# A change to a kernel

A Trainium2 kernel in raw Bass. Each change is traced through the code before it is run; then its result is given, and at the end why.

## The inputs

From the reference program:

~~~python
kernel_name = 'mk_conv_attn_hybrid_d4_conv_nhwc256_r4_5ef033'
~~~

The reference program's inputs, by name, type and shape:

~~~text
x: float32 [2, 16, 16, 64]
L0_conv_W_lk: float32 [64, 64]
L0_conv_W_rk: float32 [64, 64]
L0_conv_W_lv: float32 [64, 64]
L0_conv_W_rv: float32 [64, 64]
L0_conv_W_out: float32 [64, 64]
L0_conv_ln_agg_g: float32 [64]
L0_conv_ln_agg_b: float32 [64]
L0_conv_W1: float32 [64, 128]
L0_conv_b1: float32 [128]
L0_conv_W2: float32 [128, 64]
L0_conv_b2: float32 [64]
L0_conv_ln2_g: float32 [64]
L0_conv_ln2_b: float32 [64]
L1_conv_Wq: float32 [64, 64]
L1_conv_q_bias: float32 [64]
L1_conv_Wk: float32 [64, 64]
L1_conv_Wv: float32 [64, 64]
L1_conv_v_bias: float32 [64]
L1_conv_Wo: float32 [64, 64]
L1_conv_bo: float32 [64]
L2_attn_Wq: float32 [64, 512]
L2_attn_Wk: float32 [64, 512]
L2_attn_Wv: float32 [64, 512]
L2_attn_Wu: float32 [512, 64]
L2_attn_bu: float32 [64]
L2_ffn_Wr: float32 [64, 8]
L2_ffn_br: float32 [8]
L2_ffn_ln_g: float32 [8, 64]
L2_ffn_ln_b: float32 [8, 64]
L2_ffn_W1: float32 [8, 64, 256]
L2_ffn_b1: float32 [8, 256]
L2_ffn_W2: float32 [8, 256, 64]
L2_ffn_b2: float32 [8, 64]
L3_attn_norm_w: float32 [6, 64]
L3_attn_in_proj_w: float32 [6, 64, 256]
L3_attn_conv_w: float32 [6, 128, 4]
L3_attn_conv_b: float32 [6, 128]
L3_attn_x_proj_w: float32 [6, 128, 48]
L3_attn_dt_proj_w: float32 [6, 16, 128]
L3_attn_dt_proj_b: float32 [6, 128]
L3_attn_A_log: float32 [6, 128, 16]
L3_attn_D: float32 [6, 128]
L3_attn_out_proj_w: float32 [6, 128, 64]
L3_attn_norm_f_w: float32 [64]
L3_ffn_Wr: float32 [64, 8]
L3_ffn_br: float32 [8]
L3_ffn_W1: float32 [8, 64, 128]
L3_ffn_b1: float32 [8, 128]
L3_ffn_W2: float32 [8, 128, 64]
L3_ffn_b2: float32 [8, 64]
L3_ffn_gamma: float32 [64]
L3_ffn_beta: float32 [64]
~~~

## The kernel

This version passes the check below. Parts that the changes do not touch are left out, as marked.

~~~python
from contextlib import ExitStack
import numpy as np
import concourse.bass as bass
from concourse import mybir
F32 = mybir.dt.float32
BF16 = mybir.dt.bfloat16
ALU = mybir.AluOpType
ACT = mybir.ActivationFunctionType
AX = mybir.AxisListType
P = 128
B, GRID, D = 2, 16, 64
N = GRID * GRID
HALF = N // P
NG = HALF * B
H8 = 8
NE = 8
HID2 = 256
NL, DI, DS, RANK = 6, 128, 16, 16
SG = 4
NSG = DS // SG
UNITS = NL * B
EPS = 1e-5
CAPACITY = 80.0
LOG1P = np.polynomial.Polynomial(
    np.polynomial.chebyshev.Chebyshev.interpolate(
        lambda u: np.log1p(u) / np.maximum(u, 1e-300), 8, domain=[0, 1]).convert(
        kind=np.polynomial.Polynomial).coef)
def quadratics():
    roots = LOG1P.roots()
    upper = sorted((r for r in roots if r.imag > 0), key=lambda r: r.real)
    k2 = float(LOG1P.coef[-1]) ** (1.0 / len(upper))
    k = k2 ** 0.5
    return [(k, -k * r.real, k2 * r.imag ** 2) for r in upper]
class Columns:
    def __init__(self, blocks):
        self.at, self.size = {}, 0
        for name, n in blocks:
            self.at[name] = (self.size, n)
            self.size += n
    def of(self, tensor, name, rows=P):
        a, n = self.at[name]
        return tensor[0:rows, a:a + n]
CONST = Columns([("ident", P), ("heads", P), ("pairs", P), ("rope", 4 * N),
# ... lines 44 to 49 left out
WM = Columns([("inu", P), ("cw", 2 * P), ("inz", P), ("xp", 112), ("dtw", P), ("out", D),
              ("alog", DS), ("cb", 1), ("dtb", 1), ("d", 1), ("norm", 1)])
ROWS = Columns([(n, D) for n in ("agg_g", "agg_b", "b2", "ln2_g", "ln2_b", "vb", "bo", "bu", "normf",
                                 "gamma", "beta")] + [("br2", NE), ("br3", NE)])
def hybrid(nc, x, const, w0, w1, w2, w3, w5, wm, rows, out):
    ctx = ExitStack()
    with ctx:
        def sb(name, shape, dt=F32):
            return ctx.enter_context(nc.sbuf_tensor(name, shape, dt))
        spill = nc.dram_tensor("spill", (B, DS + SG, N), F32, kind="Internal").ap()
        sems = {}
        def sem(name):
            if name not in sems:
                sems[name] = ctx.enter_context(nc.semaphore(name))
            return sems[name]
        cst = sb("cst", [P, CONST.size])
        w0t, w1t, w2t = sb("w0t", [P, W0.size]), sb("w1t", [P, W1.size]), sb("w2t", [P, W2.size])
        w3t, w5t = sb("w3t", [P, W3.size]), sb("w5t", [P, W5.size])
        wmt = [sb(f"wmt{k}", [P, WM.size]) for k in range(2)]
        rowt = sb("rowt", [P, ROWS.size])
        X = sb("X", [P, HALF, B, D])
        Y = sb("Y", [P, HALF, B, D])
        Z = sb("Z", [P, HALF, B, D])
        T2a = sb("T2a", [P, N])
        T2b = sb("T2b", [P, N])
        big = sb("big", [P, 6 * 4096])
        stats = sb("stats", [P, 9, NG, 6])
        mv = sb("mv", [P, 9, NG, 2])
        lnv = sb("lnv", [P, 9, NG])
        rstd = sb("rstd", [P, 9, NG])
        small = sb("small", [P, 512])
        b1e_t = sb("b1e", [P, 2 * NE])
        b1e = b1e_t[:]
        pick_b = sb("pick_b", [P, 32], BF16)
        PS = ctx.enter_context(nc.psum_tensor("PS", [P, 8, 512], F32))
        ident = CONST.of(cst, "ident")
        rope = CONST.of(cst, "rope").rearrange("p (t n) -> p t n", t=4)
        head_mask = lambda i: CONST.of(cst, "heads")[:, 8 * i:8 * i + 1]
        def row(name):
            n = ROWS.at[name][1]
            return ROWS.of(rowt, name).unsqueeze(1).to_broadcast([P, NG, n])
        def groups(tm):
            return tm[:].rearrange("p a b c -> p (a b) c")
        Xg, Yg, Zg = groups(X), groups(Y), groups(Z)
        def half_tm(tm, a):
            return tm[:, a].rearrange("p b c -> p (b c)")
# ... lines 96 to 124 left out
        w2w = big[:, 4096:5120].rearrange("p (b e c) -> p b e c", b=B, e=NE)
        y_bank = (2, 6, 0, 2)
        y_ones, y_b2w = big[0:NE, 5120:5248], small[0:NE, 384:512]
        two = lambda name, shape, dt=F32: [sb(f"{name}{n}", shape, dt) for n in range(2)]
        halves = lambda at, n, inner: [big[:, at + n * t:at + n * (t + 1)].rearrange("p (s n) -> p s n", n=inner)
                                       for t in range(2)]
        bsp = halves(0, (DS - SG) * N, N)
        dbu = big[:, 8192:12288].rearrange("p (g s n) -> p g s n", g=NSG, s=SG)
        hst = halves(12288, SG * N, N) + halves(22528, SG * N, N)
        csp = halves(20480, SG * N, N)
        hc = big[:, 16384:20480].rearrange("p (g s n) -> p g s n", g=NSG, s=SG)
        sp_q = halves(14336, 4 * N, N)
        sg, zs = two("sg", [P, 2, N]), two("zs", [P, N])
        uc, gz, dt, dtu, yg = (two(n, [P, N]) for n in ("uc", "gz", "dt", "dtu", "yg"))
        sp_u, sp_m = two("sp_u", [P, N]), two("sp_m", [P, N])
        ht = two("ht", [P, N + 4])
        hs2 = two("hs2", [P, HALF, P])
        xds, stack = two("xds", [P, N]), two("stack", [P, N], BF16)
        rest = sb("rest", [96, N])
        wcv, alog, amat = two("wcv", [P, 2 * P]), two("alog", [P, DS]), two("amat", [P, DS])
        dmat = two("dmat", [P, P])
        ssq, msq, rms = two("ssq", [P, 2]), two("msq", [P, 2]), two("rms", [P, 2])
        hbias = two("hbias", [P, 1])
        half_t, power_t = sb("half_t", [P, 1]), sb("power_t", [P, 1])
        sqs = sb("sqs", [P, HALF, D])
        eps_t, zero_t, quad_t = sb("eps_t", [P, 1]), sb("zero_t", [P, 1]), sb("quad_t", [P, 4])
        da = [PS[:, 2 * t:2 * t + 2].rearrange("p c (s n) -> p (c s) n", n=N) for t in range(2)]
        BCv = PS[:, 4:6].rearrange("p c (s n) -> p (c s) n", n=N)
        yps, idle_ps = PS[:, 6, 0:N], PS[:, 6, N:2 * N]
        ups, xd = PS[:, 7, 0:N], PS[0:112, 7, 0:N]
        tr, zps, dtp = (PS[:, 7, N:2 * N] for _ in range(3))
        hidp = PS[:, 7, 0:P].rearrange("p (a c) -> p a c", a=HALF)
        def pair_of(bank, c):
            at = bank + 2 * (c // 2)
            return PS[:, at:at + 2, (c % 2) * N:(c % 2 + 1) * N]
        def layer_loaded(eng, i, s):
            eng.wait_ge(sem(f"ld_wm{(s // 2) % 2}"), i * 16 + 16 * (s // 4 + 1))
        block = ctx.enter_context(nc.Block())
        @block.sync
        def _(sp):
            xin = x.rearrange("b (a r) c d -> (r c) a b d", a=HALF)
            for a in range(HALF):
                sp.dma_start(X[:, a], xin[:, a]).then_inc(sem("ld_x"), 16)
            nid = CONST.at["rope"][0]
            sp.dma_start(cst[:, 0:nid], const[:, 0:nid]).then_inc(sem("ld_ident"), 16)
            sp.dma_start(w0t[:], w0).then_inc(sem("ld_w0"), 16)
            sp.dma_start(rowt[:], rows.partition_broadcast(P)).then_inc(sem("ld_rows"), 16)
            sp.dma_start(cst[:, nid:], const[:, nid:]).then_inc(sem("ld_const"), 16)
            sp.dma_start(w1t[:], w1).then_inc(sem("ld_w1"), 16)
            sp.dma_start(w2t[:], w2).then_inc(sem("ld_w2"), 16)
            sp.dma_start(w3t[:], w3).then_inc(sem("ld_w3"), 16)
            for k in range(2):
                sp.dma_start(wmt[k][:], wm[k]).then_inc(sem(f"ld_wm{k}"), 16)
            sp.dma_start(w5t[:], w5).then_inc(sem("ld_w5"), 16)
            for u in range(UNITS):
                n, b = u // 2 + 1, u % 2
                if b == 1 and 2 <= n < NL:
                    sp.wait_ge(sem("m_hid"), 2 * n - 2)
                    sp.dma_start(wmt[n % 2][:], wm[n]).then_inc(sem(f"ld_wm{n % 2}"), 16)
                sp.wait_ge(sem("m_xds"), u + 1)
                sp.dma_start(spill[b], xds[b][SG:DS + 2 * SG, :]).then_inc(sem("st_B"), 16)
                sp.wait_ge(sem("st_B"), 16 * (u + 1))
                for g in range(1, NSG):
                    rows_of = spill[b, SG * (g - 1):SG * g].rearrange("s n -> (s n)")
                    sp.dma_start(bsp[b][:, SG * (g - 1):SG * g].rearrange("p s n -> p (s n)"),
                                 rows_of.partition_broadcast(P)).then_inc(sem(f"ld_B{b}{g}"), 16)
                rows_of = spill[b, DS:DS + SG].rearrange("s n -> (s n)")
                sp.dma_start(csp[b][:].rearrange("p s n -> p (s n)"),
                             rows_of.partition_broadcast(P)).then_inc(sem(f"ld_C{b}"), 16)
            sp.wait_ge(sem("result"), 1)
            oview = out.rearrange("b (a r) c d -> (r c) a b d", a=HALF)
            for a in range(HALF):
                sp.dma_start(oview[:, a], Z[:, a]).then_inc(sem("stored"), 16)
            sp.wait_ge(sem("stored"), 16 * HALF)
        @block.tensor
        def _(pe):
            def to_T2(src, dst, ready, count, done):
                pe.wait_ge(sem(ready), count)
                for a in range(HALF):
                    last = pe.transpose(dst[:, a * P:(a + 1) * P], half_tm(src, a), ident)
                last.then_inc(sem(done), 1)
            def by_batch(dst, weights, src):
                for b in range(B):
                    r = slice(64 * b, 64 * b + 64)
                    last = pe.matmul(dst(b), weights(r), src[r], start=True, stop=True)
                return last
            pe.wait_ge(sem("ld_x"), 16 * HALF)
            to_T2(X, PS[:, 0, 0:N], "ld_ident", 16, "turned")
            pe.wait_ge(sem("ld_w0"), 16)
            pe.wait_ge(sem("turned_sb"), 1)
            for t, name in enumerate(("lk", "rk", "lv", "rv")):
                last = pe.matmul(PS[:, 1 + t // 2, (t % 2) * N:(t % 2 + 1) * N], W0.of(w0t, name), T2a[:],
                                 start=True, stop=True)
# ... lines 218 to 258 left out
            pe.wait_ge(sem("ld_w1"), 16)
            for t, name in enumerate(("q", "qs", "k", "ks")):
                last = pe.matmul(PS[:, t // 2, (t % 2) * N:(t % 2 + 1) * N], W1.of(w1t, name), T2a[:],
                                 start=True, stop=True)
# ... lines 263 to 268 left out
            def attention(base, score_ops, value_ops):
                n = B * H8
                for i in range(-2, n + 1):
# ... lines 272 to 275 left out
                    if 0 <= i < n:
# ... lines 277 to 283 left out
                        last.then_inc(sem("h_t"), 1)
                    if i >= 2 and i % 2 == 0:
                        pe.wait_ge(sem("h_pT"), base + i)
                        value_ops(i - 2).then_inc(sem("h_av"), 1)
            def r_scores(i):
                if i == 0:
                    pe.wait_ge(sem("r_rope"), 2)
                pe.wait_ge(sem("r_qm"), i + 1)
                for a in range(2):
                    last = pe.matmul(PS[:, i % 2, a * N:(a + 1) * N], qm[:, i, a * P:(a + 1) * P], roped[:, 1],
                                     start=True, stop=True)
                return last
            def r_values(i):
                b, h = divmod(i, H8)
                g, j = 2 * b + h // 4, 32 * (h % 4)
                if i == 0:
                    pe.wait_ge(sem("r_vs"), 3)
                for m in range(2):
                    for t in range(2):
                        last = pe.matmul(PS[j + 32 * t:j + 32 * t + 32, 4 + g // 2, (g % 2) * N:(g % 2 + 1) * N],
                                         vpad[:, m, b, h + t], probsT[:, i % 4 + t, m], start=(m == 0), stop=(m == 1))
                return last
# ... lines 306 to 317 left out
            pe.wait_ge(sem("ld_w2"), 16)
            for t, name in enumerate(("q", "k")):
                for c in range(4):
                    last = by_batch(lambda b: pair_of(4 * t, c)[:, b],
# ... lines 322 to 330 left out
            def a_scores(i):
                b, h = divmod(i, H8)
                c = h // 2
                if i == 0:
                    pe.wait_ge(sem("a_k"), 4)
                    pe.wait_ge(sem("a_vs"), NG)
                for a in range(2):
                    last = pe.matmul(PS[:, i % 2, a * N:(a + 1) * N], qz[:, c, h % 2, b, a * P:(a + 1) * P],
                                     kT[:, c, b], start=True, stop=True)
                return last
            def a_values(i):
                b, h = divmod(i, H8)
                for m in range(2):
                    for t in range(2):
                        last = pe.matmul(PS[64 * t:64 * t + 64, 4 + h // 2, b * N:(b + 1) * N],
                                         v2[:, m, b, (h + t) * D:(h + t + 1) * D],
                                         probsT[:, i % 4 + t, m], start=(m == 0), stop=(m == 1))
                return last
# ... lines 349 to 369 left out
            for e in range(2 * NE):
                if e >= 4 and e % 2 == 0:
                    pe.wait_ge(sem("x_gelu"), e - 2)
                last = by_batch(lambda b: pair_of(4, e % 4)[:, b], lambda r: w1g[r, e * P:(e + 1) * P], T2b)
# ... lines 374 to 406 left out
            def prep_transpose(u, k, b):
                pe.wait_ge(sem("m_hs"), u + 1)
                for a in range(HALF):
                    last = pe.transpose(tr[:, a * P:(a + 1) * P], hs2[b][:, a], ident)
                last.then_inc(sem("m_tr"), 1)
            def prep_in(u, k, b, layers):
                pe.wait_ge(sem("m_ht"), u * 2 + 2)
                pe.wait_ge(sem("m_wc"), layers)
                pe.matmul(ups, wcv[k][:, 0:P], ht[b][:, 3:3 + N], start=True, stop=False)
                pe.matmul(ups, wcv[k][:, P:2 * P], ht[b][:, 1:1 + N], start=False, stop=True)
                pe.matmul(zps, WM.of(wmt[k], "inz", 64), ht[b][0:64, 3:3 + N], start=True, stop=True)\
                    .then_inc(sem("m_zp"), 1)
            def prep_x(u, k, b):
                pe.wait_ge(sem("m_uc"), u + 1)
                pe.wait_ge(sem("m_zs"), u + 1)
                pe.matmul(xd, WM.of(wmt[k], "xp"), uc[b][:], start=True, stop=True).then_inc(sem("m_xd"), 1)
            def prep_dt(u, k, b):
                pe.wait_ge(sem("m_xds"), u + 1)
                pe.matmul(dtp, WM.of(wmt[k], "dtw")[96:112], xds[b][96:112], start=True, stop=True).then_inc(sem("m_dtp"), 1)
            def spread_b(u, b):
                pe.wait_ge(sem("m_stack"), u + 1)
                for c in range(SG // 2):
                    for s in range(2):
                        col = 2 * c + s
                        last = pe.matmul(PS[:, 4 + c, s * N:(s + 1) * N],
                                         pick_b[0:96, col:col + 1].to_broadcast([96, P]), stack[b][0:96],
                                         start=True, stop=True)
                last.then_inc(sem("m_B"), 1)
            def spread_c(u, b, g):
                for c in range(SG // 2):
                    for s in range(2):
                        col = DS + SG * g + 2 * c + s
                        last = pe.matmul(PS[:, 4 + c, s * N:(s + 1) * N],
                                         pick_b[0:96, col:col + 1].to_broadcast([96, P]), stack[b][0:96],
                                         start=True, stop=True)
                last.then_inc(sem("m_C"), 1)
            def sum_skip(u, k, b):
                pe.matmul(yps, dmat[k][:], uc[b][:], start=True, stop=False)
            def keep_awake(count):
                for _ in range(count):
                    pe.matmul(idle_ps, ident, CONST.of(cst, "rope")[:, 0:N], start=True, stop=True)
            def sum_y(u, b, g):
                if g == 1:
                    pe.wait_ge(sem("m_hc_pool"), u + 1)
                else:
                    pe.wait_ge(sem("m_hc"), u * 3 + max(g, 1))
                for s in range(SG):
                    last = pe.matmul(yps, ident, hc[:, g, s], start=False,
                                     stop=(g == NSG - 1 and s == SG - 1))
                if g == NSG - 1:
                    last.then_inc(sem("m_y"), 1)
            def out_proj(u, k, b):
                pe.wait_ge(sem("m_gate"), u + 1)
                for a in range(HALF):
                    last = pe.matmul(hidp[:, a], yg[b][:, a * P:(a + 1) * P], WM.of(wmt[k], "out"),
                                     start=True, stop=True)
                last.then_inc(sem("m_hid"), 1)
            def pe_step(i, s, first=False, last=False):
# ... lines 465 to 487 left out
                if not last:
                    prep_dt(u + 1, nk, nb)
                pe.wait_ge(sem("m_hc"), u * 3 + 2)
                spread_c(u, b, 3)
# ... lines 492 to 535 left out
        def _(v):
            def ln(j, src, dst, gain=None, shift=None):
                for g in range(NG):
                    v.bn_stats(stats[:, j, g], src[:, g]).then_inc(sem("ln_stats"), 1)
                for g in range(NG):
                    v.wait_ge(sem("ln_stats"), j * NG + g + 1)
                    v.bn_aggr(mv[:, j, g], stats[:, j, g]).then_inc(sem("ln_aggr"), 1)
                v.wait_ge(sem("ln_rstd"), j + 1)
                for g in range(NG):
                    v.tensor_scalar(dst[:, g], src[:, g], mv[:, j, g, 0:1], rstd[:, j, g:g + 1],
                                    ALU.subtract, ALU.mult).then_inc(sem("ln_norm"), 1)
                if gain is not None:
                    v.wait_ge(sem("ld_rows"), 16)
                    v.wait_ge(sem("ln_norm"), (j + 1) * NG)
# ... lines 550 to 553 left out
            def chain(ins):
                steps[0] += 1
                ins.then_inc(sem("v_chain"), 1)
                v.wait_ge(sem("v_chain"), steps[0])
# ... lines 558 to 566 left out
            for c in range(9):
# ... lines 568 to 572 left out
                if c > 0:
# ... lines 574 to 576 left out
                    v.tensor_tensor(strip(shifted, d), PS[:, d].rearrange("p (a q) -> p a q", a=GRID), m,
                                    ALU.subtract).then_inc(sem("e_shift"), 1)
            v.wait_ge(sem("e_exp"), 4)
            v.wait_ge(sem("e_lvrv"), 4)
# ... lines 581 to 611 left out
            chain(v.tensor_tensor(small[:, 4:5], small[:, 2:3], small[:, 2:3], ALU.mult))
            v.tensor_tensor(small[:, 5:6], small[:, 3:4], small[:, 4:5], ALU.subtract).then_inc(sem("g_var"), 1)
            v.wait_ge(sem("g_rstd"), 1)
            v.tensor_scalar(T2a[:], xT, small[:, 2:3], small[:, 7:8], ALU.subtract, ALU.mult)\
                .then_inc(sem("g_x"), 1)
            v.wait_ge(sem("ld_const"), 16)
            bias = ("qb", "qsb")
            for t in range(2):
                v.wait_ge(sem("r_proj"), t + 1)
                for s in range(2):
                    src = PS[:, t, s * N:(s + 1) * N]
                    if t == 0:
                        v.scalar_tensor_tensor(ropet[:, t, s], src, W1.of(w1t, bias[s]), rope[:, 2 * t + s],
                                               ALU.add, ALU.mult).then_inc(sem("r_half"), 1)
                    else:
                        v.tensor_tensor(ropet[:, t, s], src, rope[:, 2 * t + s], ALU.mult)\
                            .then_inc(sem("r_half"), 1)
                v.wait_ge(sem("r_half"), 2 * t + 2)
# ... lines 630 to 684 left out
            def over(ap, n=NG):
                return ap.unsqueeze(2).to_broadcast([P, n, NE])
            def softmax_shift(dst, src, top, n):
                chain(v.tensor_reduce(top, per(src, n), AX.X, ALU.max))
                chain(v.tensor_tensor(per(dst, n), per(src, n), over(top, n), ALU.subtract))
            def top2(mask, p, n, gt, eq):
                sh = [P, n, NE, NE]
                mine = per(p, n).unsqueeze(3).to_broadcast(sh)
                other = per(p, n).unsqueeze(2).to_broadcast(sh)
                view = lambda t: t.rearrange("p (g e j) -> p g e j", g=n, e=NE)
                before = CONST.of(cst, "before").rearrange("p (e j) -> p e j", e=NE).unsqueeze(1).to_broadcast(sh)
                v.tensor_tensor(view(gt), other, mine, ALU.is_gt).then_inc(sem("consts0"), 1)
                chain(v.tensor_tensor(view(eq), other, mine, ALU.is_equal))
                chain(v.tensor_tensor(view(eq), view(eq), before, ALU.mult))
                chain(v.tensor_tensor(gt, gt, eq, ALU.add))
                chain(v.tensor_reduce(mask, view(gt), AX.X, ALU.add))
                chain(v.tensor_scalar(mask, mask, 1.5, None, ALU.is_lt))
# ... lines 702 to 729 left out
            v.wait_ge(sem("x_out"), 1)
            chain(v.tensor_tensor(Xg, Xg, PS[:, 7, 0:NG * D].rearrange("p (g c) -> p g c", g=NG), ALU.add))
            ln(5, Xg, Yg)
            v.wait_ge(sem("ln_norm"), 6 * NG)
            v.memset(PS[:, 0:4].rearrange("p c (s n) -> p (c s) n", n=N)[:, :, 0:1], 0.0).then_inc(sem("consts0"), 1)
            def prep_uc(u, k, b):
                v.wait_ge(sem("m_sig"), u * 2 + 1)
                v.wait_ge(sem("m_zs"), u + 1)
                v.scalar_tensor_tensor(uc[b][:], ups, WM.of(wmt[k], "cb"), sg[b][:, 0], ALU.add, ALU.mult)\
                    .then_inc(sem("m_uc"), 1)
            def gate(u, k, b):
                v.wait_ge(sem("m_y"), u + 1)
                v.wait_ge(sem("m_gz"), u + 1)
                v.tensor_tensor(yg[b][:], yps, gz[b][:], ALU.mult).then_inc(sem("m_gate"), 1)
            def residual(u, b):
                v.wait_ge(sem("m_hid"), u + 1)
                v.tensor_tensor(Y[:, :, b], Y[:, :, b], hidp, ALU.add).then_inc(sem("m_res"), 1)
            def prep_dt(u, b):
                for q in range(4):
                    cq = quadratics()[q][2]
                    v.wait_ge(sem("m_q"), u * 5 + q + 1)
                    if q > 0:
                        v.wait_ge(sem("m_poly"), u * 4 + q)
                    src = sp_u[b][:] if q == 0 else dt[b][:]
                    v.scalar_tensor_tensor(dt[b][:], sp_q[b][:, q], cq, src, ALU.add, ALU.mult)\
                        .then_inc(sem("m_poly"), 1)
                v.wait_ge(sem("m_poly"), u * 4 + 4)
                v.wait_ge(sem("m_q"), u * 5 + 5)
                v.tensor_tensor(dt[b][:], dt[b][:], sp_m[b][:], ALU.add).then_inc(sem("m_dt"), 1)
                v.wait_ge(sem("m_dt"), u + 1)
                v.wait_ge(sem("m_uc"), u + 1)
                v.tensor_tensor(dtu[b][:], dt[b][:], uc[b][:], ALU.mult).then_inc(sem("m_dtu"), 1)
            def v_step(i, s, first=False, last=False):
                u = i * 4 + s
                k, b = (s // 2) % 2, s % 2
                nk, nb = ((s + 1) // 2) % 2, (s + 1) % 2
                pk = ((s - 1) // 2) % 2
                flat = lambda t: t.rearrange("p s n -> p (s n)")
                prep_dt(u, b)
                if not first:
                    gate(u + -1, pk, nb)
                v.wait_ge(sem("m_B"), u + 1)
                v.wait_ge(sem("m_dtu"), u + 1)
                v.tensor_tensor(dbu[:, 0], dtu[b][:].unsqueeze(1).to_broadcast([P, SG, N]), BCv, ALU.mult)\
                    .then_inc(sem("m_dbu0"), 1)
                if not first:
                    residual(u + -1, nb)
                for g in range(NSG):
                    if g == 0:
                        v.wait_ge(sem("m_dbu0"), u + 1)
                    else:
                        v.wait_ge(sem("m_dbu"), u * 3 + g)
                    v.wait_ge(sem("m_da"), u * NSG + g + 1)
                    if g == 1 and not first:
                        v.wait_ge(sem("m_hc_pool"), u)
                    v.tensor_tensor_scan(flat(hst[g][:]), flat(da[g % 2]), flat(dbu[:, g]),
                                         0.0, ALU.mult, ALU.add).then_inc(sem("m_h"), 1)
                    if g == 2 and not last:
                        prep_uc(u + 1, nk, nb)
                    if g != 1:
                        v.wait_ge(sem("m_h"), u * NSG + g + 1)
# ... lines 791 to 864 left out
        def _(act):
            act.preload_act_table_set("natural_log_exp_and_others")
            copy = lambda dst, src, **kw: act.activation(dst, src, ACT.Copy, **kw)
            def root(j):
                act.wait_ge(sem("ln_aggr"), (j + 1) * NG)
                act.activation(lnv[:, j], mv[:, j, :, 1], ACT.Ln, bias=eps_t[:]).then_inc(sem("ln_log"), 1)
                act.wait_ge(sem("ln_log"), j + 1)
                act.activation(rstd[:, j], lnv[:, j], ACT.Exp, scale=-0.5).then_inc(sem("ln_rstd"), 1)
            act.wait_ge(sem("consts"), 1)
            act.wait_ge(sem("e_proj"), 1)
# ... lines 875 to 877 left out
            for c in range(8):
                act.wait_ge(sem("e_shift"), c + 1)
                act.activation(strip(expd, c), strip(shifted, c), ACT.Exp, scale=8.0 ** -0.5)\
                    .then_inc(sem("e_exp"), 1)
            root(0)
# ... lines 883 to 886 left out
            act.wait_ge(sem("g_var"), 1)
            act.activation(small[:, 6:7], small[:, 5:6], ACT.Ln, bias=eps_t[:]).then_inc(sem("g_log"), 1)
            act.wait_ge(sem("g_log"), 1)
            act.activation(small[:, 7:8], small[:, 6:7], ACT.Exp, scale=-0.5).then_inc(sem("g_rstd"), 1)
            def attention(base):
                n = B * H8
                for i in range(n + 1):
                    if i < n:
# ... lines 895 to 897 left out
                        for a in range(2):
                            act.activation(probs[:, i % 2, a], PS[:, i % 2, a * N:(a + 1) * N], ACT.Exp,
                                           bias=rowmax[:, i, a:a + 1], accum_out=rowsum[:, i, a:a + 1])\
                                .then_inc(sem("h_exp"), 1)
# ... lines 902 to 922 left out
            act.wait_ge(sem("x_shift"), 1)
            act.activation(rt(32, 32), rt(0, 32), ACT.Exp).then_inc(sem("x_exp"), 1)
            act.wait_ge(sem("x_b1s"), 1)
            for e in range(2 * NE):
# ... lines 927 to 938 left out
            def prep_norm(u, k, b, ready=None):
                if ready is None:
                    act.wait_ge(sem("m_res"), u + -1)
                else:
                    act.wait_ge(sem(ready[0]), ready[1])
                for a in range(HALF):
                    act.activation(sqs[:, a], Y[:, a, b], ACT.Square, scale=D ** -0.5,
                                   accum_out=ssq[b][:, a:a + 1]).then_inc(sem("m_ssq"), 1)
            def prep_ht(u, k, b):
                act.wait_ge(sem("m_tr"), u + 1)
                for c in range(2):
                    rows_ = slice(64 * c, 64 * c + 64)
                    act.activation(ht[b][rows_, 3 + c:3 + c + N], tr[rows_], ACT.Copy,
                                   scale=WM.of(wmt[k], "norm")[rows_]).then_inc(sem("m_ht"), 1)
            def prep_sig(u, k, b):
                act.wait_ge(sem("m_zp"), u + 1)
                for s, src in enumerate((ups, zps)):
                    act.activation(sg[b][:, s], src, ACT.Tanh, scale=0.5, bias=hbias[k][:] if s == 0 else 0.0)\
                        .then_inc(sem("m_tanh"), 1)
                    if s == 1:
                        act.activation(zs[b][:], zps, ACT.Copy).then_inc(sem("m_zs"), 1)
                    act.wait_ge(sem("m_tanh"), u * 2 + s + 1)
                    act.activation(sg[b][:, s], sg[b][:, s], ACT.Copy, scale=0.5, bias=0.5).then_inc(sem("m_sig"), 1)
            def prep_xd(u, k, b):
                act.wait_ge(sem("m_xd"), u + 1)
                act.activation(xds[b][0:112], xd, ACT.Copy).then_inc(sem("m_xds"), 1)
                act.wait_ge(sem("m_xds"), u + 1)
                act.activation(stack[b][0:96], xds[b][0:96], ACT.Copy).then_inc(sem("m_hi"), 1)
            def prep_softplus(u, k, b):
                act.wait_ge(sem("m_dtp"), u + 1)
                dtb = WM.of(wmt[k], "dtb")
                act.activation(sp_u[b][:], dtp, ACT.Abs, bias=dtb).then_inc(sem("m_abs"), 1)
                act.wait_ge(sem("m_abs"), u + 1)
                act.activation(sp_u[b][:], sp_u[b][:], ACT.Exp, scale=-1.0).then_inc(sem("m_u"), 1)
                act.wait_ge(sem("m_u"), u + 1)
                for q, (kq, bq, _) in enumerate(quadratics()):
                    act.activation(sp_q[b][:, q], sp_u[b][:], ACT.Square, scale=kq, bias=quad_t[:, q:q + 1])\
                        .then_inc(sem("m_q"), 1)
                act.activation(sp_m[b][:], dtp, ACT.Relu, bias=dtb).then_inc(sem("m_q"), 1)
            def decay(u, k, b, g, states=range(SG), behind=True):
                if behind and states[0] == 0:
                    act.wait_ge(sem("m_h"), u * NSG + g + -1)
                for n in states:
                    col = SG * g + n
                    one = act.activation(da[g % 2][:, n, 1:N], dt[b][:, 1:N], ACT.Exp, scale=amat[k][:, col:col + 1])
                    if n == SG - 1:
                        one.then_inc(sem("m_da"), 1)
            def prep_weights(u, k, b):
                if b == 0:
                    act.activation(alog[k][:], WM.of(wmt[k], "alog"), ACT.Exp).then_inc(sem("m_alog"), 1)
            def a_step(i, s, first=False, last=False):
                u = i * 4 + s
                k, b = (s // 2) % 2, s % 2
                nk, nb = ((s + 1) // 2) % 2, (s + 1) % 2
                act.wait_ge(sem("m_dt"), u + 1)
                act.wait_ge(sem("m_a"), i * 2 + s // 2 + 1)
                decay(u, k, b, 0, behind=not first)
                if not last:
                    if nb == 0:
                        layer_loaded(act, i, s + 1)
                    prep_norm(u + 1, nk, nb, ("ln_norm", 6 * NG) if first else None)
                decay(u, k, b, 1, behind=not first)
                if not last:
                    prep_weights(u + 1, nk, nb)
                    prep_ht(u + 1, nk, nb)
                decay(u, k, b, 2)
                if not last:
                    prep_sig(u + 1, nk, nb)
                decay(u, k, b, 3, range(2))
                if not last:
                    prep_xd(u + 1, nk, nb)
                decay(u, k, b, 3, range(2, SG))
                if not last:
                    prep_softplus(u + 1, nk, nb)
            act.wait_ge(sem("ld_wm0"), 16)
            prep_weights(0, 0, 0)
            prep_norm(0, 0, 0, ("ln_norm", 6 * NG))
            prep_ht(0, 0, 0)
            prep_sig(0, 0, 0)
            prep_xd(0, 0, 0)
            prep_softplus(0, 0, 0)
            a_step(0, 0, first=True)
            with act.Fori(0, 2) as i:
                for s in range(1, 5):
                    a_step(i, s)
            for s in range(9, 12):
                a_step(0, s, last=(s == 11))
            act.preload_act_table_set("natural_log_exp_and_others")
            act.wait_ge(sem("n_sum"), 1)
            act.activation(small[:, 4:8], small[:, 0:4], ACT.Ln, scale=1.0 / D, bias=eps_t[:])\
                .then_inc(sem("n_log"), 1)
            act.wait_ge(sem("n_log"), 1)
            act.activation(small[:, 8:12], small[:, 4:8], ACT.Exp, scale=-0.5).then_inc(sem("n_rstd"), 1)
            root(6)
            slg, spr, swt = small[:, 32:48], small[:, 48:64], small[:, 64:80]
            for n, dst in enumerate((spr, spr, swt)):
                act.wait_ge(sem("y_shift"), n + 1)
                act.activation(dst, slg, ACT.Exp).then_inc(sem("y_exp"), 1)
            for e in range(NE):
                act.wait_ge(sem("y_h"), e // 2 + 1)
                act.activation(hid5[:, e], pair_of(y_bank[e // 2], e % 2), ACT.Gelu,
                               bias=W5.of(w5t, "b1")[:, e:e + 1]).then_inc(sem("y_gelu"), 1)
            act.preload_act_table_set("natural_log_exp_and_others")
            root(7)
        @block.gpsimd
        def _(pool):
            for q, (_, bq, _) in enumerate(quadratics()):
                pool.memset(quad_t[:, q:q + 1], bq).then_inc(sem("consts0"), 1)
            pool.memset(zero_t[:], 0.0).then_inc(sem("consts0"), 1)
            pool.memset(half_t[:], 0.5).then_inc(sem("consts0"), 1)
            pool.memset(power_t[:], -0.5).then_inc(sem("consts0"), 1)
            pool.memset(eps_t[:], EPS).then_inc(sem("consts"), 1)
            pool.wait_ge(sem("e_projs"), 2)
            pool.wait_ge(sem("e_lkrk"), 8)
            for c in range(8):
                l = proj[:, 2].rearrange("p (x a) -> p a x", a=GRID)[:, :, 2 * c:2 * c + 2]
                r = proj[:, 3].rearrange("p (a y) -> p a y", a=GRID)
                pool.tensor_tensor(strip(lvrv, c).rearrange("p a (x y) -> p a x y", y=GRID),
                                   l.unsqueeze(3).to_broadcast([P, GRID, 2, GRID]),
                                   r.unsqueeze(2).to_broadcast([P, GRID, 2, GRID]), ALU.mult)\
                    .then_inc(sem("e_lvrv"), 1)
            pool.wait_ge(sem("e_exp"), 8)
            pool.wait_ge(sem("e_lvrv"), 8)
            pool.tensor_tensor(half_of(shifted, 1), half_of(expd, 1), half_of(lvrv, 1), ALU.mult).then_inc(sem("e_ev"), 1)
            for b in range(B):
                pool.memset(ht[b][:], 0.0).then_inc(sem("consts0"), 1)
            pool.memset(qz, 0.0).then_inc(sem("consts0"), 1)
            pool.wait_ge(sem("ld_const"), 16)
            pool.tensor_copy(pick_b[:], CONST.of(cst, "pick")).then_inc(sem("consts0"), 1)
            pool.wait_ge(sem("e_o"), 1)
            pool.memset(vpad, 0.0).then_inc(sem("r_vs"), 1)
# ... lines 1070 to 1073 left out
            for e in range(NE):
                pool.tensor_scalar(w1g[:, e * HID2:(e + 1) * HID2], W3.of(w3t, "w1")[:, e * HID2:(e + 1) * HID2],
                                   W3.of(w3t, "g")[:, e:e + 1], None, ALU.mult).then_inc(sem("x_w1g"), 1)
            def prep_weights(i, s, k):
                layer_loaded(pool, i, s)
                pool.tensor_tensor(hbias[k][:], WM.of(wmt[k], "cb"), half_t[:], ALU.mult).then_inc(sem("consts0"), 1)
                pool.tensor_tensor(wcv[k][:].rearrange("p (t n) -> p t n", t=2),
                                   WM.of(wmt[k], "inu").unsqueeze(1).to_broadcast([P, 2, P]),
                                   WM.of(wmt[k], "cw").rearrange("p (t n) -> p t n", t=2), ALU.mult)\
                    .then_inc(sem("m_wc"), 1)
            def prep_rates(i, s, k):
                pool.wait_ge(sem("m_alog"), i * 2 + s // 2 + 1)
                pool.tensor_tensor(amat[k][:], zero_t[:].to_broadcast([P, DS]), alog[k][:], ALU.subtract)\
                    .then_inc(sem("m_a"), 1)
                pool.tensor_tensor(dmat[k][:], ident, WM.of(wmt[k], "d").to_broadcast([P, P]), ALU.mult)\
                    .then_inc(sem("consts0"), 1)
            def prep_scale(u, b):
                pool.wait_ge(sem("m_ssq"), u * 2 + 2)
                pool.tensor_tensor(msq[b][:], ssq[b][:], eps_t[:].to_broadcast([P, 2]), ALU.add)\
                    .then_inc(sem("m_msq"), 1)
                pool.wait_ge(sem("m_msq"), u + 1)
                pool.tensor_tensor(rms[b][:], msq[b][:], power_t[:].to_broadcast([P, 2]), ALU.pow)\
                    .then_inc(sem("m_rms"), 1)
                pool.wait_ge(sem("m_rms"), u + 1)
                sh = [P, HALF, 2, D]
                pool.tensor_tensor(hs2[b][:].rearrange("p a (c e) -> p a c e", c=2),
                                   Y[:, :, b].unsqueeze(2).to_broadcast(sh),
                                   rms[b][:].unsqueeze(2).unsqueeze(3).to_broadcast(sh), ALU.mult)\
                    .then_inc(sem("m_hs"), 1)
            def prep_gz(u, b):
                pool.wait_ge(sem("m_zs"), u + 1)
                pool.wait_ge(sem("m_sig"), u * 2 + 2)
                pool.tensor_tensor(gz[b][:], zs[b][:], sg[b][:, 1], ALU.mult).then_inc(sem("m_gz"), 1)
            def prep_stack(u, b):
                pool.wait_ge(sem("m_hi"), u + 1)
                pool.wait_ge(sem("m_xds"), u + 1)
                pool.tensor_tensor(rest[:], xds[b][0:96], stack[b][0:96], ALU.subtract).then_inc(sem("m_split"), 1)
                pool.wait_ge(sem("m_split"), u * 3 + 1)
                pool.tensor_tensor(stack[b][32:64], rest[32:64], zero_t[32:64].to_broadcast([32, N]),
                                   ALU.add).then_inc(sem("m_split"), 1)
                pool.wait_ge(sem("m_split"), u * 3 + 2)
                pool.tensor_tensor(stack[b][64:96], rest[64:96], zero_t[64:96].to_broadcast([32, N]),
                                   ALU.add).then_inc(sem("m_split"), 1)
                pool.wait_ge(sem("m_split"), u * 3 + 3)
                pool.tensor_tensor(stack[b][64:96], rest[64:96], stack[b][64:96], ALU.subtract)\
                    .then_inc(sem("m_stack"), 1)
            def drive(i, s, g, first=False):
                u, b = i * 4 + s, s % 2
                if g == 1:
                    pool.wait_ge(sem("m_stack"), u + 1)
                    pool.wait_ge(sem("m_dtu"), u + 1)
                pool.wait_ge(sem(f"ld_B{b}{g}"), i * 32 + 16 * (s // 2 + 1))
                if not first:
                    pool.wait_ge(sem("m_h"), u * NSG + g + 1 - NSG)
                pool.tensor_tensor(dbu[:, g], dtu[b][:].unsqueeze(1).to_broadcast([P, SG, N]),
                                   bsp[b][:, SG * (g - 1):SG * g], ALU.mult).then_inc(sem("m_dbu"), 1)
            def weigh(i, s):
                u, b = i * 4 + s, s % 2
                pool.wait_ge(sem(f"ld_C{b}"), i * 32 + 16 * (s // 2 + 1))
                pool.wait_ge(sem("m_h"), u * NSG + 2)
                pool.tensor_tensor(hc[:, 1], hst[1][:], csp[b][:], ALU.mult).then_inc(sem("m_hc_pool"), 1)
            def p_step(i, s, first=False, last=False):
                u, k, b = i * 4 + s + 1, ((s + 1) // 2) % 2, (s + 1) % 2
                drive(i, s, 1, first)
                if not last:
                    prep_scale(u, b)
                    if b == 0:
                        prep_weights(i, s + 1, k)
                drive(i, s, 2, first)
                drive(i, s, 3, first)
                weigh(i, s)
                if not last:
                    if b == 0:
                        prep_rates(i, s + 1, k)
                    prep_gz(u, b)
                    prep_stack(u, b)
            pool.wait_ge(sem("x_out"), 1)
            prep_weights(0, 0, 0)
            prep_scale(0, 0)
            prep_rates(0, 0, 0)
            prep_gz(0, 0)
            prep_stack(0, 0)
            p_step(0, 0, first=True)
            with pool.Fori(0, 2) as i:
                for s in range(1, 5):
                    p_step(i, s)
            for s in range(9, 12):
                p_step(0, s, last=(s == 11))
def constants():
    c = np.zeros((P, CONST.size), np.float32)
    part = lambda name, rows=P: CONST.of(c, name, rows)
    r = np.arange(P)
    part("ident")[:] = np.eye(P)
    part("heads")[:] = r[:, None] // 8 == r[None, :] // 8
    part("pairs")[:] = 0.5 * (r[:, None] // 2 == r[None, :] // 2)
    inv = 1.0 / 10000.0 ** (np.arange(0, 8, 2) / 8.0)
    ang = np.arange(N)[None, :] * inv[r % 4][:, None]
    cos, sin = np.cos(ang), np.sin(ang) * np.where(r % 8 < 4, -1.0, 1.0)[:, None]
    scale = 8.0 ** -0.5
    part("rope")[:] = np.concatenate([cos * scale, sin * scale, cos, sin], axis=1)
# ... lines 1174 to 1181 left out
def twice(w):
    return np.concatenate([w, w], axis=0)
def diagonal(w):
    z = np.zeros_like(w)
    return np.concatenate([np.concatenate([w, z], 1), np.concatenate([z, w], 1)], 0)
def packed(columns, parts):
    out = np.zeros((P, columns.size), np.float32)
    for name, value in parts.items():
        value = np.asarray(value, np.float32)
        columns.of(out, name, value.shape[0])[:] = value
    return out
def laid_out(i):
# ... lines 1194 to 1218 left out
    for n in range(NL):
# ... lines 1220 to 1224 left out
        dtw[96:112] = m["dt_proj_w"][n]
        layers.append(packed(WM, {
            "inu": twice(m["in_proj_w"][n][:, :DI]), "cw": cw, "inz": m["in_proj_w"][n][:, DI:],
            "xp": np.concatenate([xp[:, RANK:]] * 3 + [xp[:, :RANK]], axis=1), "dtw": dtw,
            "out": m["out_proj_w"][n], "alog": m["A_log"][n], "cb": col(m["conv_b"][n]),
            "dtb": col(m["dt_proj_b"][n]), "d": col(m["D"][n]), "norm": twice(col(m["norm_w"][n]))}))
    rows = np.concatenate([np.asarray(i[n]).reshape(-1) for n in (
# ... lines 1232 to 1234 left out
    return {"x": np.ascontiguousarray(i["x"]), "const": constants(), "w0": w0, "w1": w1, "w2": w2, "w3": w3,
            "w5": w5, "wm": np.stack(layers), "rows": rows}
def kernel(**inputs):
    import concourse.bacc as bacc
    from concourse.bass_utils import run_bass_kernel_spmd
    arrays = laid_out({n: np.asarray(v) for n, v in inputs.items()})
    nc = bacc.Bacc("TRN2", target_bir_lowering=False, num_devices=1)
    args = [nc.dram_tensor("in_" + n, a.shape, F32, kind="ExternalInput").ap() for n, a in arrays.items()]
    out = nc.dram_tensor("out", (B, GRID, GRID, D), F32, kind="ExternalOutput").ap()
    hybrid(nc, *args, out)
    r = run_bass_kernel_spmd(nc, [{"in_" + n: a for n, a in arrays.items()}], core_ids=[0])
    return r.results[0]["out"]
~~~

## The check

Each version is built for the chip and then run in the instruction-level simulator with its race detector on. The run must end, and the outputs must be finite and agree with the reference within bounds. A version can fail by a data race, a semaphore race, a deadlock, NaN or inf, wrong values, a read of memory that it has not written, or a refusal by the build. The simulator fills memory that was never written with NaN and refuses most reads of bytes that still belong to an earlier tile.

## Change 1, to the kernel above

~~~diff
--- before.py
+++ after.py
@@ -140,14 +140,14 @@
         ht = two("ht", [P, N + 4])
         hs2 = two("hs2", [P, HALF, P])
         xds, stack = two("xds", [P, N]), two("stack", [P, N], BF16)
-        rest = sb("rest", [96, N])
+        rest = sb("rest", [64, N])
         wcv, alog, amat = two("wcv", [P, 2 * P]), two("alog", [P, DS]), two("amat", [P, DS])
         dmat = two("dmat", [P, P])
         ssq, msq, rms = two("ssq", [P, 2]), two("msq", [P, 2]), two("rms", [P, 2])
         hbias = two("hbias", [P, 1])
         half_t, power_t = sb("half_t", [P, 1]), sb("power_t", [P, 1])
         sqs = sb("sqs", [P, HALF, D])
-        eps_t, zero_t, quad_t = sb("eps_t", [P, 1]), sb("zero_t", [P, 1]), sb("quad_t", [P, 4])
+        eps_t, zero_t, quad_t = sb("eps_t", [P, 1]), sb("zero_t", [P, 1]), sb("quad_t", [P, 8])
         da = [PS[:, 2 * t:2 * t + 2].rearrange("p c (s n) -> p (c s) n", n=N) for t in range(2)]
         BCv = PS[:, 4:6].rearrange("p c (s n) -> p (c s) n", n=N)
         yps, idle_ps = PS[:, 6, 0:N], PS[:, 6, N:2 * N]
@@ -745,15 +745,18 @@
                 v.wait_ge(sem("m_hid"), u + 1)
                 v.tensor_tensor(Y[:, :, b], Y[:, :, b], hidp, ALU.add).then_inc(sem("m_res"), 1)
             def prep_dt(u, b):
-                for q in range(4):
+                for q in range(2, 4):
                     cq = quadratics()[q][2]
                     v.wait_ge(sem("m_q"), u * 5 + q + 1)
-                    if q > 0:
-                        v.wait_ge(sem("m_poly"), u * 4 + q)
-                    src = sp_u[b][:] if q == 0 else dt[b][:]
+                    if q > 2:
+                        v.wait_ge(sem("m_poly"), u * 3 + 1)
+                    src = sp_u[b][:] if q == 2 else dt[b][:]
                     v.scalar_tensor_tensor(dt[b][:], sp_q[b][:, q], cq, src, ALU.add, ALU.mult)\
                         .then_inc(sem("m_poly"), 1)
-                v.wait_ge(sem("m_poly"), u * 4 + 4)
+                v.wait_ge(sem("m_quartic"), u * 3 + 3)
+                v.wait_ge(sem("m_poly"), u * 3 + 2)
+                v.tensor_tensor(dt[b][:], dt[b][:], sp_q[b][:, 0], ALU.mult).then_inc(sem("m_poly"), 1)
+                v.wait_ge(sem("m_poly"), u * 3 + 3)
                 v.wait_ge(sem("m_q"), u * 5 + 5)
                 v.tensor_tensor(dt[b][:], dt[b][:], sp_m[b][:], ALU.add).then_inc(sem("m_dt"), 1)
                 v.wait_ge(sem("m_dt"), u + 1)
@@ -975,17 +978,18 @@
                     act.activation(sp_q[b][:, q], sp_u[b][:], ACT.Square, scale=kq, bias=quad_t[:, q:q + 1])\
                         .then_inc(sem("m_q"), 1)
                 act.activation(sp_m[b][:], dtp, ACT.Relu, bias=dtb).then_inc(sem("m_q"), 1)
-            def decay(u, k, b, g, states=range(SG), behind=True):
-                if behind and states[0] == 0:
+            def prep_middle(u, b):
+                act.wait_ge(sem("m_rest"), u + 1)
+                act.activation(stack[b][0:64], rest[0:64], ACT.Copy).then_inc(sem("m_mid"), 1)
+            def decay(u, k, b, g, behind=True):
+                if behind:
                     act.wait_ge(sem("m_h"), u * NSG + g + -1)
-                for n in states:
+                for n in range(SG):
                     col = SG * g + n
                     one = act.activation(da[g % 2][:, n, 1:N], dt[b][:, 1:N], ACT.Exp, scale=amat[k][:, col:col + 1])
-                    if n == SG - 1:
-                        one.then_inc(sem("m_da"), 1)
-            def prep_weights(u, k, b):
-                if b == 0:
-                    act.activation(alog[k][:], WM.of(wmt[k], "alog"), ACT.Exp).then_inc(sem("m_alog"), 1)
+                one.then_inc(sem("m_da"), 1)
+            def prep_weights(k):
+                act.activation(alog[k][:], WM.of(wmt[k], "alog"), ACT.Exp).then_inc(sem("m_alog"), 1)
             def a_step(i, s, first=False, last=False):
                 u = i * 4 + s
                 k, b = (s // 2) % 2, s % 2
@@ -999,24 +1003,26 @@
                     prep_norm(u + 1, nk, nb, ("ln_norm", 6 * NG) if first else None)
                 decay(u, k, b, 1, behind=not first)
                 if not last:
-                    prep_weights(u + 1, nk, nb)
                     prep_ht(u + 1, nk, nb)
                 decay(u, k, b, 2)
                 if not last:
                     prep_sig(u + 1, nk, nb)
-                decay(u, k, b, 3, range(2))
+                decay(u, k, b, 3)
                 if not last:
                     prep_xd(u + 1, nk, nb)
-                decay(u, k, b, 3, range(2, SG))
-                if not last:
                     prep_softplus(u + 1, nk, nb)
+                    prep_middle(u + 1, nb)
+                if s in (0, 2, 4):
+                    layer_loaded(act, i, s + 2)
+                    prep_weights(1 - k)
             act.wait_ge(sem("ld_wm0"), 16)
-            prep_weights(0, 0, 0)
+            prep_weights(0)
             prep_norm(0, 0, 0, ("ln_norm", 6 * NG))
             prep_ht(0, 0, 0)
             prep_sig(0, 0, 0)
             prep_xd(0, 0, 0)
             prep_softplus(0, 0, 0)
+            prep_middle(0, 0)
             a_step(0, 0, first=True)
             with act.Fori(0, 2) as i:
                 for s in range(1, 5):
@@ -1042,8 +1048,9 @@
             root(7)
         @block.gpsimd
         def _(pool):
-            for q, (_, bq, _) in enumerate(quadratics()):
+            for q, (_, bq, cq) in enumerate(quadratics()):
                 pool.memset(quad_t[:, q:q + 1], bq).then_inc(sem("consts0"), 1)
+                pool.memset(quad_t[:, 4 + q:5 + q], cq).then_inc(sem("consts0"), 1)
             pool.memset(zero_t[:], 0.0).then_inc(sem("consts0"), 1)
             pool.memset(half_t[:], 0.5).then_inc(sem("consts0"), 1)
             pool.memset(power_t[:], -0.5).then_inc(sem("consts0"), 1)
@@ -1104,19 +1111,24 @@
                 pool.wait_ge(sem("m_zs"), u + 1)
                 pool.wait_ge(sem("m_sig"), u * 2 + 2)
                 pool.tensor_tensor(gz[b][:], zs[b][:], sg[b][:, 1], ALU.mult).then_inc(sem("m_gz"), 1)
-            def prep_stack(u, b):
+            def prep_rest(u, b):
                 pool.wait_ge(sem("m_hi"), u + 1)
                 pool.wait_ge(sem("m_xds"), u + 1)
-                pool.tensor_tensor(rest[:], xds[b][0:96], stack[b][0:96], ALU.subtract).then_inc(sem("m_split"), 1)
-                pool.wait_ge(sem("m_split"), u * 3 + 1)
-                pool.tensor_tensor(stack[b][32:64], rest[32:64], zero_t[32:64].to_broadcast([32, N]),
-                                   ALU.add).then_inc(sem("m_split"), 1)
-                pool.wait_ge(sem("m_split"), u * 3 + 2)
-                pool.tensor_tensor(stack[b][64:96], rest[64:96], zero_t[64:96].to_broadcast([32, N]),
-                                   ALU.add).then_inc(sem("m_split"), 1)
-                pool.wait_ge(sem("m_split"), u * 3 + 3)
-                pool.tensor_tensor(stack[b][64:96], rest[64:96], stack[b][64:96], ALU.subtract)\
+                pool.tensor_tensor(rest[:], xds[b][0:64], stack[b][0:64], ALU.subtract).then_inc(sem("m_rest"), 1)
+            def prep_low(u, b):
+                pool.wait_ge(sem("m_mid"), u + 1)
+                pool.wait_ge(sem("m_quartic"), u * 3 + 3)
+                pool.tensor_tensor(stack[b][32:64], rest[32:64], stack[b][32:64], ALU.subtract)\
                     .then_inc(sem("m_stack"), 1)
+            def prep_quartic(u, b):
+                for q in range(2):
+                    pool.wait_ge(sem("m_q"), u * 5 + q + 1)
+                    if q == 0:
+                        pool.wait_ge(sem("m_rest"), u + 1)
+                    pool.tensor_tensor(sp_q[b][:, q], sp_q[b][:, q], quad_t[:, 4 + q:5 + q].to_broadcast([P, N]),
+                                       ALU.add).then_inc(sem("m_quartic"), 1)
+                pool.wait_ge(sem("m_quartic"), u * 3 + 2)
+                pool.tensor_tensor(sp_q[b][:, 0], sp_q[b][:, 0], sp_q[b][:, 1], ALU.mult).then_inc(sem("m_quartic"), 1)
             def drive(i, s, g, first=False):
                 u, b = i * 4 + s, s % 2
                 if g == 1:
@@ -1137,22 +1149,26 @@
                 drive(i, s, 1, first)
                 if not last:
                     prep_scale(u, b)
-                    if b == 0:
-                        prep_weights(i, s + 1, k)
                 drive(i, s, 2, first)
                 drive(i, s, 3, first)
                 weigh(i, s)
                 if not last:
-                    if b == 0:
-                        prep_rates(i, s + 1, k)
                     prep_gz(u, b)
-                    prep_stack(u, b)
+                    prep_rest(u, b)
+                    prep_quartic(u, b)
+                    prep_low(u, b)
+                if s in (0, 2, 4):
+                    pool.wait_ge(sem("m_stack"), u + 1)
+                    prep_weights(i, s + 2, 1 - k)
+                    prep_rates(i, s + 2, 1 - k)
             pool.wait_ge(sem("x_out"), 1)
             prep_weights(0, 0, 0)
             prep_scale(0, 0)
             prep_rates(0, 0, 0)
             prep_gz(0, 0)
-            prep_stack(0, 0)
+            prep_rest(0, 0)
+            prep_quartic(0, 0)
+            prep_low(0, 0)
             p_step(0, 0, first=True)
             with pool.Fori(0, 2) as i:
                 for s in range(1, 5):
~~~

### Trace

1. Hunks, in order.
 - `rest` goes from 96 to 64 rows; `quad_t` from 4 to 8 columns.
 - DVE `prep_dt` handles only q=2,3, then multiplies by `sp_q[b][:, 0]`. `m_poly` drops to 3 per unit, and there is a wait on the new `m_quartic`.
 - Act gains `prep_middle` (`m_rest` in, `m_mid` out). `decay` is no longer split. `prep_weights(k)` loses its guard.
 - `a_step` does decay 3 whole before `prep_xd`, appends `prep_middle`, and at s in (0,2,4) computes `alog[1-k]`.
 - Pool writes the constants `cq` into columns 4..7.
 - Pool `prep_stack` is replaced by `prep_rest`, `prep_low` and `prep_quartic`; `m_split` is gone.
 - `p_step` moves weights and rates to the end of s in (0,2,4). The prologues follow.

2. Space and shapes. `rest` keeps 1024 bytes per partition and `quad_t` grows by 16 bytes, which is negligible. `rest[:]`, `xds[b][0:64]` and `stack[b][0:64]` agree at 64 rows, and `prep_low` uses rows 32:64 on every operand. Pool touches SBUF only. Columns 4..7 of `quad_t` are written by the memset loop before the first `prep_quartic`. No operand problem appears.

3. Does the new split still sum to B and C? Act `stack[b][0:96]` copies bf16(xds), so all three 32-row thirds hold hi. `rest` = xds − hi on rows 0:64. `prep_middle` overwrites rows 0:64 with bf16(rest), so rows 0:32 are mid and rows 32:64 are mid. `prep_low` makes rows 32:64 rest − mid. Rows 64:96 stay hi. The thirds are now mid, low, hi where they were hi, mid, low. `"xp": np.concatenate([xp[:, RANK:]] * 3` makes the thirds equal before the split, and `spread_b` sums rows 0:96 with one `pick_b` column. The constants for "pick" are left out, but the passing sum already needed equal weights per third. The values therefore keep.

4. Ordering inside the split. `rest` is written after `m_hi` u+1 and `m_xds` u+1. Act overwrites `stack` after `m_rest` u+1, so Pool's read of it is finished. Pool reads the new rows after `m_mid` u+1. PE's wait on `m_stack` u+1 covers Act's rows through Pool's `m_mid` wait, and rows 64:96 through `m_hi`.
 `rest` is a single buffer. Unit u+1's write follows Pool's `m_mid` wait for unit u, and `drive(i, s, 1)` waits on `m_stack` u+1, the completion of `prep_low`, before the next `prep_rest`. The hazard is closed by that line.

5. The polynomial. Before: u·(q0+c0)(q1+c1)(q2+c2)(q3+c3). After: DVE forms u·(q2+c2)(q3+c3), and Pool forms (q0+c0)(q1+c1) in place. LOG1P has degree 8, so there are four pairs. `m_poly` for u=0: q=2 raises it to 1; q=3 waits 1 and raises it to 2; the product waits 2 and raises it to 3; `sp_m` waits 3. For u=5 the waits are 16, 17, 18. `m_quartic` takes +1, +1, a wait for u·3+2, then +1, giving 3 per unit. DVE waits u·3+3. Counts match. The printed code shows no other user of `m_poly` or `m_split`; parts of PE and DVE are left out.

6. Could Pool's in-place `sp_q` collide? Pool waits `m_q` u·5+1 and u·5+2, after Act's squares 0 and 1. DVE reads columns 2 and 3 meanwhile, which are disjoint. The next writer of `sp_q[b]` is `prep_softplus(u+2)` in `a_step` u+1, behind `m_dt` u+2, and DVE's `m_dt` for u is earlier still. Memory: `sp_q` spans 14336..16384 of `big`, between `hst` (to 14336) and `hc` (from 16384). No overlap.

7. Layer numbering of the moved weights. At s=0, Act waits for `layer_loaded(act, 0, 2)`: ld_wm1 ≥ 16, and writes `alog[1]`. Trip i=0, s=2 (unit 2): ld_wm0 ≥ 32, buffer 0, layer 2. s=4 (unit 4): ld_wm1 ≥ 32, layer 3. i=1, s=2: ld_wm0 ≥ 48, layer 4. i=1, s=4: ld_wm1 ≥ 48, layer 5. With the prologue that is six layers. Units 9..11 add none. Pool's k is ((s+1)//2)%2: 0 at s=0, 1 at s=2, 0 at s=4, so 1-k names the same buffer. Pool's `m_alog` waits with s+2 are 2, 3, 4, then 5, 6, matching the increments. `a_step` waits `m_a` at 2 for unit 2 and 3 for unit 5; the counts have reached those.

8. Does waiting for the next layer's load in unit 2n deadlock? Sync loads wm[2] in its u=3 trip after `m_hid` ≥ 2. Before it, sync needs `m_xds` 3, set in `a_step` 1. When Act reaches the wait at the end of `a_step` 2, it has passed `prep_xd(3)`, which needs `m_uc` 4. DVE issues that after `residual(1)`, which waited `m_hid` 2. So sync can proceed. Unit 4 needs `m_hid` 4 and unit 8 needs 8, by the same chain. Sync never needs anything Act does after this wait before that load.

9. Are the reused buffers free? At unit 2n, Pool overwrites buffer 1-k of layer n-1, after `m_stack` for unit 2n+1.
 - `amat` and `hbias`: last Act readers are `a_step` 2n-1 and `prep_sig(2n-1)`, earlier on Act than the `prep_middle` whose `m_mid` Pool waited for.
 - `wcv`: `prep_in(2n-1)` led to the tanh of unit 2n-1.
 - `dmat`: `sum_skip(2n-1)` precedes `m_y` 2n, which `gate(2n-1)` waits for, before `prep_uc(2n+1)`, then `m_xd`, `m_xds` and Pool.
 - `alog`: its old Pool reader raised `m_a`, waited for long before.
 New readers: `wcv` through `m_wc`, `amat` through `m_a`, and `dmat` through the following unit's `m_stack`, which the first unit of the new layer must pass. The Trainium skill's PSUM page says the ScalarE and GpSimdE queues are strict FIFO, and its GPSIMD page warns that cores drift across partitions. `prep_low` covers rows 32:64 alone, but it completes only when all eight cores are done, so its `m_stack` increment proves the earlier `dmat` too; that unit's `hs2` and `dbu` work and the `m_rest` wait over later Pool instructions also intervene. `m_a` also precedes `dmat` only by issue. The new gap, a whole unit, is longer than before.

10. Cross-engine cycle in the new tail. Act: softplus(u+1), then a wait for `m_rest`. Pool: weigh(u) needs `m_h` u·4+2, which needs decay 0 and 1, already issued. Then rest, then quartic needs `m_q`, from softplus, which needs `m_dtp`. PE `prep_dt(u+1)` is printed before `spread_c(u, b, 3)` and needs only `m_xds`. `spread_b(u+1)`, which needs `m_stack`, uses the same banks 4 and 5 and so belongs after that spread. The rest of `pe_step` and its prologue is left out; in the prologue `prep_dt(0)` must precede `spread_b(0)`. Decay 3 issued whole waits for `m_h` u·4+2, also available. No printed cycle.

11. Weighing. No certain fault turned up. The riskiest new access is Act's overwrite of `stack[b][0:64]`, closed by `act.wait_ge(sem("m_rest"), u + 1)` and Pool's `m_mid` wait. The remaining doubt lies in the left-out PE order and in `dmat`, which has no semaphore of its own. The forecast is a pass.

Verdict before the run: it passes the check (chance of passing: 83 in 100).

### Result

The version passed the check. It also gave the right result on a Trainium2 chip.

## Why change 1 passed

A near version failed with a data race:

~~~text
RaceCondition: Serialization hazard (Pool instruction with Q7 core 2 reading SBUF partitions 32-47 then Pool instruction with Q7 core 0 reading SBUF partitions 32-47): the earlier instruction is Pool instruction #67 and engine Pool is only synchronized with Pool instructions through #66 when the current instruction issues; two Q7 cores both reading, or both writing, the same 16 SBUF partitions at the same time can corrupt data and hang the Pool engine (seen on trn2 hardware). Make the Pool engine wait for the earlier instruction's completion before it issues the current one.
Earlier instruction:
[cut]
~~~

From that version to this one:

~~~diff
--- before.py
+++ after.py
@@ -1118,4 +1118,5 @@
             def prep_low(u, b):
                 pool.wait_ge(sem("m_mid"), u + 1)
+                pool.wait_ge(sem("m_quartic"), u * 3 + 3)
                 pool.tensor_tensor(stack[b][32:64], rest[32:64], stack[b][32:64], ALU.subtract)\
                     .then_inc(sem("m_stack"), 1)
@@ -1158,4 +1159,5 @@
                     prep_low(u, b)
                 if s in (0, 2, 4):
+                    pool.wait_ge(sem("m_stack"), u + 1)
                     prep_weights(i, s + 2, 1 - k)
                     prep_rates(i, s + 2, 1 - k)
~~~

The risky place is Pool moving from operands that start at partition 0 to operands that start at 32. In `prep_quartic` the product `sp_q[b][:, 0], sp_q[b][:, 1]` covers 128 partitions, so Q7 core 2 reads 32-47. `prep_low` starts at 32 (`rest[32:64]`), so core 0 reads 32-47.

The near version lacked `pool.wait_ge(sem("m_quartic"), u * 3 + 3)` in `prep_low`. Its `m_mid` wait covers only `prep_rest`, through `m_rest` and Act. The message fits: core 2, then core 0, with Pool synchronized through #66. Likely #66 is the second add, awaited by `u * 3 + 2`, and #67 the product; the cut message names neither.

The added `pool.wait_ge(sem("m_stack"), u + 1)` guards the return from start 32 to the start-0 operands of `prep_weights`; its absence alone was not run. Elsewhere `drive` with g == 1 makes the same wait.

The rule, that two cores must not both read the same 16 partitions unordered, comes from the message. The Trainium skill's GPSIMD page warns only that consecutive Pool instructions are no barrier between cores, and of stale reads. In the earlier kernel the `m_split` waits, and `drive`'s `m_stack` wait, protected each change of start.

The trace in hindsight. The forecast was right, but the deciding hazard was never tested. Step 4 traced data order through `m_mid` and `m_stack`, and step 9 noted that cores drift, yet neither asked whether two cores read the same partitions when the start changes from 0 to 32 and back. Neither the `m_quartic` wait in `prep_low` nor the tail wait on `m_stack` was named as closing that. Step 10 rested on the left-out order in `pe_step` and its prologue, and step 9 left `dmat` without a semaphore of its own; the run met no deadlock or race there, and the chip run gave the right result.

To carry over. When Pool instructions are added or moved so that neighbours start at different partitions, work out which Q7 core touches each group of 16 and find the wait on the earlier one's completion, even if both only read.
